# A change to a kernel

A Trainium2 kernel in Tile for eight cores. Each change is traced through the code before it is run; then its result is given, and at the end why.

## The inputs

From the reference program:

~~~python
kernel_name = 'mk_sandwich_d1_jaxref_r8_2f93e9'
_drawn_inputs = setup_float32
def setup_float32(seed: int=0):
    np.random.seed(seed)
    _w = jnp.asarray
    def _L0_attn_setup():
        import math
        import jax, jax.numpy as jnp
        import numpy as np
        N_HEAD = 16
        key = jax.random.key(0)
        k1, k2, k3, k4 = jax.random.split(key, 4)
        B, T, C, R = (4, 256, 128, 64)
        std = 0.02
        return {'hidden_states': jax.random.normal(k1, (B, T, C), dtype=jnp.float32), 'W_basis': jax.random.normal(k2, (R, C), dtype=jnp.float32) * std, 'W_v': jax.random.normal(k3, (C, C), dtype=jnp.float32) * std, 'b_v': jnp.zeros((C,), dtype=jnp.float32), 'W_o': jax.random.normal(k4, (C, C), dtype=jnp.float32) * std, 'b_o': jnp.zeros((C,), dtype=jnp.float32)}
    _L0_attn_in = _L0_attn_setup()
    def _L0_ffn_setup():
        import jax, jax.numpy as jnp
        import numpy as np
        D_IN, D_HID = (128, 512)
        def _ternary(key, shape):
            return jax.random.randint(key, shape, -1, 2).astype(jnp.float32)
        def _tlin(x, w, s):
            return jnp.einsum('bsi,oi->bso', x, w) * s
        key = jax.random.key(0)
        ks = jax.random.split(key, 12)
        inv = lambda fan: 1.0 / np.sqrt(fan).astype(np.float32)
        return {'x': jax.random.normal(ks[0], (4, 256, D_IN), dtype=jnp.float32), 'w1_w': _ternary(ks[1], (D_HID, D_IN)), 'w1_s': jax.random.uniform(ks[2], (D_HID,), dtype=jnp.float32) * inv(D_IN), 'w2_w': _ternary(ks[3], (D_HID, D_IN)), 'w2_s': jax.random.uniform(ks[4], (D_HID,), dtype=jnp.float32) * inv(D_IN), 'h1_w': _ternary(ks[5], (D_HID, D_HID)), 'h1_s': jax.random.uniform(ks[6], (D_HID,), dtype=jnp.float32) * inv(D_HID), 'h2_w': _ternary(ks[7], (D_HID, D_HID)), 'h2_s': jax.random.uniform(ks[8], (D_HID,), dtype=jnp.float32) * inv(D_HID), 'w3_w': _ternary(ks[9], (D_IN, D_HID)), 'w3_s': jax.random.uniform(ks[10], (D_IN,), dtype=jnp.float32) * inv(D_HID)}
    _L0_ffn_in = _L0_ffn_setup()
    _d = {'L0_attn_hidden_states': _L0_attn_in['hidden_states'], 'L0_attn_W_basis': _L0_attn_in['W_basis'], 'L0_attn_W_v': _L0_attn_in['W_v'], 'L0_attn_b_v': _L0_attn_in['b_v'], 'L0_attn_W_o': _L0_attn_in['W_o'], 'L0_attn_b_o': _L0_attn_in['b_o'], 'L0_ffn_w1_w': _L0_ffn_in['w1_w'], 'L0_ffn_w1_s': _L0_ffn_in['w1_s'], 'L0_ffn_w2_w': _L0_ffn_in['w2_w'], 'L0_ffn_w2_s': _L0_ffn_in['w2_s'], 'L0_ffn_h1_w': _L0_ffn_in['h1_w'], 'L0_ffn_h1_s': _L0_ffn_in['h1_s'], 'L0_ffn_h2_w': _L0_ffn_in['h2_w'], 'L0_ffn_h2_s': _L0_ffn_in['h2_s'], 'L0_ffn_w3_w': _L0_ffn_in['w3_w'], 'L0_ffn_w3_s': _L0_ffn_in['w3_s']}
    _x0 = _d['L0_attn_hidden_states']
    _d['L0_attn_hidden_states'] = jax.random.normal(jax.random.fold_in(jax.random.key(0), 1), (8, 1024, 128), dtype=_x0.dtype)
    del _x0
    return _d
def setup_float32(seed=0):
    import zlib
    import numpy as np
    out = dict(_drawn_inputs(seed))
    spreads = {'L0_attn_b_v': (0.0, 0.1), 'L0_attn_b_o': (0.0, 0.1)}
    factors = {}
    for name, (base, spread) in spreads.items():
        noise = np.random.default_rng([zlib.crc32(name.encode()), seed]).standard_normal(out[name].shape)
        drawn = base * np.exp(spread * noise) if base else spread * noise
        out[name] = jnp.asarray(drawn.astype(out[name].dtype))
    for name, factor in factors.items():
        out[name] = (out[name] * factor).astype(out[name].dtype)
    return out
def setup_inputs():
    return {k: jnp.asarray(v).astype(jnp.bfloat16) for k, v in setup_float32(0).items()}
~~~

## The kernel

This version passes the check below.

~~~python
import math
from contextlib import ExitStack
import concourse.bass as bass
import concourse.tile as tile
from concourse import mybir
from concourse.libnrt import PhysicalAddress, get_dma_mask_from_physical, logical_to_physical_core_id
BF = mybir.dt.bfloat16
F32 = mybir.dt.float32
I32 = mybir.dt.int32
ACT = mybir.ActivationFunctionType
ALU = mybir.AluOpType
AX = mybir.AxisListType
ENG = mybir.EngineType
EPS = 1e-5
NEG = -1e30
BASIS_SAFE = 4.0
PIECES = [(0, 4), (4, 6), (6, 7), (7, 8)]
def input_shard_spec():
    rank = ("core_a", "core_b", "hbm")
    spec = {"L0_attn_hidden_states": (rank, None, None)}
    for nm in ("h1", "h2"):
        spec[f"L0_ffn_{nm}_w"] = (rank[1:], rank[0])
        spec[f"L0_ffn_{nm}_s"] = (rank[1:],)
    for nm in ("w1", "w2"):
        spec[f"L0_ffn_{nm}_w"] = (rank[1:], None)
        spec[f"L0_ffn_{nm}_s"] = (rank[1:],)
    return spec
def kernel(tc, ins, outs):
    nc = tc.nc
    x = ins["L0_attn_hidden_states"]
    out = outs[0]
    w = {k[3:]: v for k, v in ins.items()}
    with ExitStack() as es:
        const = es.enter_context(tc.tile_pool(name="const", bufs=1))
        work = es.enter_context(tc.tile_pool(name="work", bufs=4))
        small = es.enter_context(tc.tile_pool(name="small", bufs=8))
        psp = es.enter_context(tc.tile_pool(name="psp", bufs=8, space=bass.MemoryType.PSUM))
        dram = es.enter_context(tc.tile_pool(name="dram", bufs=1, space=bass.MemoryType.DRAM))
        es.enter_context(tc.manual_schedule(engines={ENG.PE, ENG.Activation, ENG.DVE, ENG.Pool, ENG.SP}))
        act, dve = nc.scalar.copy, nc.vector.tensor_copy
        def bank(nm, shape, dt=F32):
            return psp.tile(shape, dt, name=nm, tag="ps")
        x_sb = const.tile([128, 8, 128], BF, name="x_sb")
        xv = x[0].rearrange("(t p) c -> p t c", p=128)
        wb = const.tile([64, 128], BF, name="wb")
        wo = const.tile([128, 128], BF, name="wo")
        wv = const.tile([128, 128], BF, name="wv")
        hn = const.tile([128, 2, 256], BF, name="hn")
        wn = const.tile([128, 2, 128], BF, name="wn")
        w3n = const.tile([128, 512], BF, name="w3n")
        scl = const.tile([128, 4], BF, name="scl")
        vec = {}
        def load_vec(nm):
            vb = const.tile([128, 1], BF, name="vb_" + nm)
            nc.sync.dma_start(out=vb[:], in_=w[nm][:].rearrange("(p t) -> p t", t=1))
            vec[nm] = vb
        nc.scalar.preload_act_table_set("natural_log_exp_and_others")
        nc.sync.dma_start(out=x_sb[:, 0:2, :], in_=xv[:, 0:2, :])
        nc.sync.dma_start(out=x_sb[:, 2:4, :], in_=xv[:, 2:4, :])
        nc.sync.dma_start(out=wb[:], in_=w["attn_W_basis"][:, :])
        nc.sync.dma_start(out=wv[:], in_=w["attn_W_v"][:, :])
        nc.sync.dma_start(out=wo[:], in_=w["attn_W_o"][:, :])
        nc.sync.dma_start(out=x_sb[:, 4:8, :], in_=xv[:, 4:8, :])
        for i, nm in enumerate(("ffn_h1", "ffn_h2", "ffn_w1", "ffn_w2")):
            nc.sync.dma_start(out=scl[:, i:i + 1], in_=w[nm + "_s"][:].rearrange("(p t) -> p t", t=1))
        load_vec("attn_b_v")
        load_vec("attn_b_o")
        for i, nm in enumerate(("ffn_h1", "ffn_h2", "ffn_w1", "ffn_w2")):
            nc.sync.dma_start(out=hn[:, i, :] if i < 2 else wn[:, i - 2, :], in_=w[nm + "_w"][:, :])
        load_vec("ffn_w3_s")
        nc.sync.dma_start(out=w3n[:], in_=w["ffn_w3_w"][:, :])
        mine = const.tile([128, 640], BF, name="mine")
        wall = const.tile([128, 8, 640], BF, name="wall")
        half = nc.scalar.partition_id() // 4
        recvs = [dram.tile([8, (b - a) * 128, 128], BF, name=f"recv{a}") for a, b in PIECES]
        cc = es.enter_context(tc.collective(replica_groups=[list(range(8))], shared_outs=[wall[:]] + [r[:] for r in recvs], sems=1 + len(PIECES)))
        warm = const.tile([128, 512], BF, name="warm")
        nc.vector.memset(warm[:], 0.0)
        ones = const.tile([128, 128], BF, name="ones")
        nc.vector.memset(ones[:], 1.0)
        neg = const.tile([128, 128], BF, name="neg")
        nc.vector.memset(neg[:], -1.0 / 128)
        epst = const.tile([128, 1], F32, name="epst")
        nc.vector.memset(epst[:], EPS)
        mhalf = const.tile([128, 2], F32, name="mhalf")
        nc.vector.memset(mhalf[:], -0.5)
        onef = const.tile([128, 1], F32, name="onef")
        nc.vector.memset(onef[:], 1.0)
        ident = const.tile([128, 128], BF, name="ident")
        nc.gpsimd.affine_select(out=ident[:], in_=ones[:], pattern=[[-1, 128]], compare_op=ALU.is_equal,
                                fill=0.0, base=0, channel_multiplier=1)
        cent = const.tile([128, 128], BF, name="cent")
        nc.gpsimd.affine_select(out=cent[:], in_=neg[:], pattern=[[-1, 128]], compare_op=ALU.not_equal,
                                fill=1.0 - 1.0 / 128, base=0, channel_multiplier=1)
        va = const.tile([128, 8, 130], BF, name="va")
        nc.gpsimd.memset(va[:, :, 128:129], 1.0)
        wps = bank("warmps", [128, 512])
        def keep_warm(n, cols=512):
            for _ in range(n):
                nc.tensor.matmul(wps[:, 0:cols], lhsT=warm[:, 0:128], rhs=warm[:, 0:cols], start=True, stop=True)
        keep_warm(6)
        xT = const.tile([128, 1024], BF, name="xT")
        LT = const.tile([64, 1024], BF, name="LT")
        mv0 = const.tile([128, 8, 2], F32, name="mv0")
        rs0 = const.tile([128, 8], F32, name="rs0")
        lvw = const.tile([128, 192], BF, name="lvw")
        dg = const.tile([128, 8, 128], BF, name="dg")
        def x_stats(t0, t1):
            sts = []
            for t in range(t0, t1):
                st = small.tile([128, 6], F32, name="st0")
                nc.vector.bn_stats(out=st[:], in_=x_sb[:, t, :])
                sts.append(st)
            for t in range(t0, t1):
                nc.vector.bn_aggr(out=mv0[:, t, :], in_=sts[t - t0][:])
        def x_rstd(t0, t1):
            d = rs0[:, t0:t1]
            nc.scalar.activation(out=d, in_=mv0[:, t0:t1, 1], func=ACT.Ln, bias=epst[:])
            nc.scalar.activation(out=d, in_=d, func=ACT.Exp, scale=-0.5)
        def x_diag(t0, t1):
            for t in range(t0, t1):
                nc.vector.tensor_scalar(out=dg[:, t, :], in0=ident[:], scalar1=rs0[:, t:t + 1], scalar2=None, op0=ALU.mult)
        def x_cols(t0, t1):
            ps = bank("xps", [128, 512])
            n = (t1 - t0) * 128
            for u, t in enumerate(range(t0, t1)):
                nc.tensor.matmul(ps[:, u * 128:(u + 1) * 128], lhsT=x_sb[:, t, :], rhs=dg[:, t, :], start=True, stop=True)
            (dve if t0 == 4 else act)(xT[:, t0 * 128:t1 * 128], ps[:, 0:n])
        def latent(t0, t1):
            ps = bank("lps", [64, 512])
            n = (t1 - t0) * 128
            nc.tensor.matmul(ps[:, 0:n], lhsT=lvw[:, 0:64], rhs=xT[:, t0 * 128:t1 * 128], start=True, stop=True)
            nc.scalar.copy(LT[:, t0 * 128:t1 * 128], ps[:, 0:n])
        vps = [None, None]
        def values_bias(c):
            vps[c] = bank("vps", [128, 4, 128])
            for b, m in (("attn_b_v", woT), ("attn_b_o", cent)):
                nc.tensor.matmul(vps[c][:], lhsT=vec[b][:].to_broadcast([128, 128]), rhs=m[:].unsqueeze(1).to_broadcast([128, 4, 128]),
                                 start=b == "attn_b_v", stop=False)
        def values_mm(c):
            for u in range(4):
                t = c * 4 + u
                nc.tensor.matmul(vps[c][:, u, :], lhsT=xT[:, t * 128:(t + 1) * 128], rhs=lvw[:, 64:192], start=False, stop=u == 3)
        aps = bank("aps", [128, 512])
        wbps = bank("wbps", [128, 512])
        woT = const.tile([128, 128], BF, name="woT")
        wbT = const.tile([128, 64], BF, name="wbT")
        junk = const.tile([128, 128], BF, name="junk")
        nm = const.tile([128, 1], F32, name="negm")
        wvc = const.tile([128, 128], BF, name="wvc")
        gram = const.tile([64, 1], F32, name="gram")
        okm = const.tile([1, 1], I32, name="okm")
        def basis_gram():
            nc.tensor.matmul(wbps[0:64, 128:192], lhsT=lvw[:, 0:64], rhs=lvw[:, 0:64], start=True, stop=True)
            nc.scalar.activation(out=junk[0:64, 0:64], in_=wbps[0:64, 128:192], func=ACT.Square, accum_out=gram[:])
        def check_basis():
            nc.tensor.matmul(wbps[0:1, 192:193], lhsT=gram[:], rhs=onef[0:64, :], start=True, stop=True)
            nc.vector.tensor_scalar(out=okm[:], in0=wbps[0:1, 192:193], scalar1=BASIS_SAFE, scalar2=None, op0=ALU.is_le)
        xr = const.tile([128, 8, 128], BF, name="xr")
        xc = const.tile([128, 8, 128], BF, name="xc")
        xrc = const.tile([128, 8, 128], BF, name="xrc")
        xh = const.tile([128, 8, 128], BF, name="xh")
        dsc = const.tile([128, 4, 128], BF, name="dsc")
        def mu_of(c):
            return mv0[:, c * 4:c * 4 + 4, 0].unsqueeze(2).to_broadcast([128, 4, 128])
        def centred_rows(c):
            q = slice(c * 4, c * 4 + 4)
            nc.gpsimd.tensor_tensor(out=xc[:, q, :], in0=x_sb[:, q, :], in1=mu_of(c), op=ALU.subtract)
        def scale_diag():
            nc.gpsimd.tensor_tensor(out=dsc[:], in0=ident[:].unsqueeze(1).to_broadcast([128, 4, 128]),
                                    in1=scl[:].unsqueeze(2).to_broadcast([128, 4, 128]), op=ALU.mult)
        x_stats(0, 2)
        x_rstd(0, 2)
        nc.tensor.matmul(wbps[:, 0:64], lhsT=wb[:], rhs=ident[0:64, 0:64], start=True, stop=True)
        x_stats(2, 4)
        centred_rows(0)
        nc.scalar.activation(out=junk[:], in_=wv[:], func=ACT.Copy, scale=-1.0 / 128, accum_out=nm[:])
        nc.vector.tensor_copy(wbT[:], wbps[:, 0:64])
        x_rstd(2, 4)
        x_diag(0, 2)
        keep_warm(1, 256)
        nc.tensor.matmul(wbps[:, 64:128], lhsT=cent[:], rhs=wbT[:], start=True, stop=True)
        x_cols(0, 2)
        nc.vector.tensor_copy(lvw[:, 0:64], wbps[:, 64:128])
        x_diag(2, 4)
        nc.scalar.activation(out=wvc[:], in_=wv[:], func=ACT.Identity, bias=nm[:])
        nc.tensor.matmul(aps[:, 0:128], lhsT=wo[:], rhs=cent[:], start=True, stop=True)
        keep_warm(1, 384)
        latent(0, 2)
        x_cols(2, 4)
        x_stats(4, 8)
        nc.scalar.copy(woT[:], aps[:, 0:128])
        keep_warm(1, 384)
        x_rstd(4, 8)
        x_diag(4, 8)
        latent(2, 4)
        basis_gram()
        scale_diag()
        nc.tensor.matmul(aps[:, 128:256], lhsT=wvc[:], rhs=woT[:], start=True, stop=True)
        nc.scalar.copy(lvw[:, 64:192], aps[:, 128:256])
        def values(c):
            q = slice(c * 4, c * 4 + 4)
            nc.vector.tensor_copy(va[:, q, 0:128], vps[c][:])
        dw3 = const.tile([128, 128], BF, name="dw3")
        w3T = const.tile([128, 4, 128], BF, name="w3T")
        def share_weights():
            ps = bank("wt", [128, 512])
            for i in range(2):
                for k in range(2):
                    nc.tensor.matmul(ps[:, (i * 2 + k) * 128:(i * 2 + k + 1) * 128], lhsT=hn[:, i, k * 128:(k + 1) * 128], rhs=dsc[:, i, :],
                                     start=True, stop=True)
            pw = bank("wtw", [128, 256])
            for i in range(2):
                nc.tensor.matmul(pw[:, i * 128:(i + 1) * 128], lhsT=wn[:, i, :], rhs=dsc[:, 2 + i, :], start=True, stop=True)
            nc.scalar.copy(mine[:, 0:512], ps[:])
            nc.scalar.copy(mine[:, 512:640], pw[:, bass.ds(half * 128, 128)])
            cc.remote_dma_broadcast_einops(wall[:], mine[:], remote_sem=cc.sems[0], repeat="R p f -> S p R f")
            cc.wait_inc(cc.sems[0], 16, acquire=[wall[:]])
        def hcols(layer, k, o):
            a = layer * 256 + (k % 2) * 128
            return wall[:, (k // 2) * 4 + o, a:a + 128]
        H1, H2 = 0, 1
        def prep_w3(e):
            ps = bank("w3p", [128, 4, 128])
            for i in range(4):
                nc.tensor.matmul(ps[:, i, :], lhsT=w3n[:, i * 128:(i + 1) * 128], rhs=dw3[:], start=True, stop=True)
            e(w3T[:], ps[:])
        pT = const.tile([128, 36 * 128], BF, name="pT")
        GROUPS = [[(0, 0, 1), (1, 0, 2)], [(2, 0, 3)], [(3, 0, 4)], [(4, 0, 4)], [(5, 0, 4)], [(4, 4, 5), (5, 4, 6)],
                  [(6, 0, 4)], [(7, 0, 4)], [(6, 4, 7)], [(7, 4, 8)]]
        pos = {}
        for grp in GROUPS:
            for j, i0, i1 in grp:
                for i in range(i0, i1):
                    pos[j, i] = len(pos) * 128
        def pblk(j, i, n=1):
            return pT[:, pos[j, i]:pos[j, i] + n * 128]
        xT2 = const.tile([128, 1024], BF, name="xT2")
        sall = const.tile([128, 8], F32, name="sall")
        hh = [const.tile([128, 4, 512], BF, name=f"hh{c}") for c in range(2)]
        ys = [None] * 4
        def lcol(t0, t1):
            return LT[:, t0 * 128:t1 * 128]
        def scores(gi):
            sk = bank("sk", [128, 512])
            n = 0
            for j, i0, i1 in GROUPS[gi]:
                for i in range(i0, i1):
                    nc.tensor.matmul(sk[:, n:n + 128], lhsT=lcol(i, i + 1), rhs=lcol(j, j + 1), start=True, stop=True)
                    n += 128
            j, i0, _ = GROUPS[gi][0]
            nc.scalar.activation(out=pblk(j, i0, n // 128), in_=sk[:, 0:n], func=ACT.Exp, scale=0.125)
        def masks(gi):
            for j, i0, i1 in GROUPS[gi]:
                if i1 == j + 1:
                    nc.gpsimd.affine_select(out=pblk(j, j), in_=pblk(j, j), pattern=[[1, 128]], compare_op=ALU.is_ge, fill=0.0, base=0,
                                            channel_multiplier=-1)
        def safe_scores(j, mq, mk):
            m2 = small.tile([128, 2], F32, name="m2")
            nb = (j + 4) // 4
            for b in range(nb):
                i0, i1 = b * 4, min(j + 1, b * 4 + 4)
                sq = bank("sq", [128, 512])
                n = (i1 - i0) * 128
                nc.tensor.matmul(sq[:, 0:n], lhsT=lcol(j, j + 1), rhs=lcol(i0, i1), start=True, stop=i1 <= j)
                if i1 == j + 1:
                    nc.tensor.matmul(sq[:, n - 128:n], lhsT=ident[:], rhs=mq[:], start=False, stop=True)
                nc.vector.tensor_reduce(out=m2[:, b:b + 1], in_=sq[:, 0:n], axis=AX.X, op=ALU.max, negate=True)
            if nb == 2:
                nc.vector.tensor_tensor(out=m2[:, 0:1], in0=m2[:, 0:1], in1=m2[:, 1:2], op=ALU.min)
            dm = work.tile([128, 128], BF, name="dm")
            nc.vector.tensor_scalar(out=dm[:], in0=ident[:], scalar1=m2[:, 0:1], scalar2=None, op0=ALU.mult)
            for b in range(nb):
                i0, i1 = b * 4, min(j + 1, b * 4 + 4)
                sk = bank("sks", [128, 512])
                n = (i1 - i0) * 128
                for i in range(i0, i1):
                    sl = sk[:, (i - i0) * 128:(i - i0 + 1) * 128]
                    nc.tensor.matmul(sl, lhsT=lcol(i, i + 1), rhs=lcol(j, j + 1), start=True, stop=False)
                    nc.tensor.matmul(sl, lhsT=ones[:], rhs=dm[:], start=False, stop=i != j)
                    if i == j:
                        nc.tensor.matmul(sl, lhsT=ident[:], rhs=mk[:], start=False, stop=True)
                nc.scalar.activation(out=pblk(j, i0, i1 - i0), in_=sk[:, 0:n], func=ACT.Exp, scale=0.125)
        def attend(pr):
            if ys[pr] is None:
                ys[pr] = bank("y", [128, 2, 129])
            for u in range(2):
                j = pr * 2 + u
                for i in range(j + 1):
                    nc.tensor.matmul(ys[pr][:, u, :], lhsT=pblk(j, i), rhs=va[:, i, 0:129], start=i == 0, stop=i == j)
        def sums(pr):
            nc.vector.tensor_copy(sall[:, pr * 2:pr * 2 + 2], ys[pr][:, :, 128])
        rsl = [const.tile([128, 2], F32, name=f"rs1{p}") for p in range(4)]
        rsm = [const.tile([128, 2], F32, name=f"rs2{p}") for p in range(4)]
        def pool_rstd(dst, var, eng=None):
            if eng:
                ve = small.tile([128, 2], F32, name="ve")[:, 0:var.shape[-1]]
                eng.tensor_scalar(out=ve, in0=var, scalar1=EPS, scalar2=None, op0=ALU.add)
                var = ve
            nc.gpsimd.tensor_tensor(out=dst, in0=var, in1=mhalf[:, 0:var.shape[-1]], op=ALU.pow)
        def mean_square(dst, src):
            sq = work.tile([128, 128], BF, name="sq")
            nc.scalar.activation(out=sq[:], in_=src, func=ACT.Square, scale=1.0 / math.sqrt(128.0), accum_out=dst)
        def norm1(pr):
            mv = small.tile([128, 2, 2], F32, name="mv1")
            s = sall[:, pr * 2:pr * 2 + 2]
            s2 = small.tile([128, 2], F32, name="s2")
            sts = []
            for u in range(2):
                st = small.tile([128, 6], F32, name="st1")
                nc.vector.bn_stats(out=st[:], in_=ys[pr][:, u, 0:128])
                sts.append(st)
            nc.vector.scalar_tensor_tensor(out=s2[:], in0=s, scalar=EPS, in1=s, op0=ALU.mult, op1=ALU.mult)
            for u in range(2):
                nc.vector.bn_aggr(out=mv[:, u, :], in_=sts[u][:])
            nc.vector.tensor_tensor(out=s2[:], in0=s2[:], in1=mv[:, :, 1], op=ALU.add)
            pool_rstd(rsl[pr][:], s2[:])
        def norm2(pr, by_act):
            var = small.tile([128, 2, 2], F32, name="mv2")
            for u in range(2):
                t = pr * 2 + u
                nc.vector.scalar_tensor_tensor(out=xrc[:, t, :], in0=ys[pr][:, u, 0:128], scalar=rsl[pr][:, u:u + 1], in1=xc[:, t, :],
                                               op0=ALU.mult, op1=ALU.add)
                if by_act:
                    mean_square(var[:, u, 1:2], xrc[:, t, :])
            if not by_act:
                sts = []
                for u in range(2):
                    st = small.tile([128, 6], F32, name="st2")
                    nc.vector.bn_stats(out=st[:], in_=xrc[:, pr * 2 + u, :])
                    sts.append(st)
                for u in range(2):
                    nc.vector.bn_aggr(out=var[:, u, :], in_=sts[u][:])
            pool_rstd(rsm[pr][:], var[:, :, 1], nc.gpsimd if by_act else nc.vector)
        def normed_rows(pr, eng):
            for u in range(2):
                t = pr * 2 + u
                if eng == "dve":
                    nc.vector.tensor_scalar(out=xh[:, t, :], in0=xrc[:, t, :], scalar1=rsm[pr][:, u:u + 1], scalar2=None, op0=ALU.mult)
                else:
                    nc.gpsimd.tensor_tensor(out=xh[:, t, :], in0=xrc[:, t, :], in1=rsm[pr][:, u:u + 1].to_broadcast([128, 128]), op=ALU.mult)
        def normed_cols(pr, eng):
            tp = bank("tp", [128, 256], BF)
            for u in range(2):
                nc.tensor.transpose(tp[:, u * 128:(u + 1) * 128], xh[:, pr * 2 + u, :], ident[:])
            eng(xT2[:, pr * 256:(pr + 1) * 256], tp[:])
        def residual_rows(c):
            q = slice(c * 4, c * 4 + 4)
            nc.gpsimd.tensor_tensor(out=xr[:, q, :], in0=xrc[:, q, :], in1=mu_of(c), op=ALU.add)
        def glu(c):
            cols = slice(c * 512, (c + 1) * 512)
            for o in range(4):
                p1 = bank("p1", [128, 512])
                nc.tensor.matmul(p1[:], lhsT=wall[:, o, 512:640], rhs=xT2[:, cols], start=True, stop=True)
                g = work.tile([128, 512], BF, name="g")
                nc.scalar.activation(out=g[:], in_=p1[:], func=ACT.Silu)
                p2 = bank("p2", [128, 512])
                nc.tensor.matmul(p2[:], lhsT=wall[:, 4 + o, 512:640], rhs=xT2[:, cols], start=True, stop=True)
                nc.vector.tensor_tensor(out=hh[c][:, o, :], in0=p2[:], in1=g[:], op=ALU.mult)
        scores(0)
        masks(0)
        scores(1)
        masks(1)
        scores(2)
        masks(2)
        x_cols(4, 8)
        values_bias(0)
        values_mm(0)
        values(0)
        latent(4, 8)
        check_basis()
        values_bias(1)
        values_mm(1)
        attend(0)
        sums(0)
        norm1(0)
        keep_warm(1, 256)
        attend(1)
        sums(1)
        norm1(1)
        share_weights()
        scores(3)
        norm2(0, False)
        scores(4)
        scores(5)
        masks(5)
        values(1)
        scores(6)
        flag = nc.values_load(okm[0:1, 0:1], engines=[ENG.PE, ENG.Activation, ENG.DVE, ENG.Pool, ENG.SP], min_val=0, max_val=1)
        scores(7)
        norm2(1, False)
        scores(8)
        masks(8)
        scores(9)
        masks(9)
        attend(2)
        normed_rows(0, "dve")
        attend(3)
        with tc.If(flag == 0):
            mq = const.tile([128, 128], BF, name="mq")
            nc.gpsimd.memset(mq[:], 0.0)
            mk = const.tile([128, 128], BF, name="mk")
            nc.gpsimd.affine_select(out=mk[:], in_=mq[:], pattern=[[1, 128]], compare_op=ALU.is_ge,
                                    fill=NEG, base=0, channel_multiplier=-1)
            nc.gpsimd.affine_select(out=mq[:], in_=mq[:], pattern=[[-1, 128]], compare_op=ALU.is_ge,
                                    fill=NEG, base=0, channel_multiplier=1)
            for pr in range(4):
                for u in range(2):
                    safe_scores(pr * 2 + u, mq, mk)
                attend(pr)
            for pr in range(2):
                sums(pr)
                norm1(pr)
                norm2(pr, False)
            normed_rows(0, "dve")
        nc.scalar.preload_act_table_set("silu_and_others")
        normed_cols(0, dve)
        normed_rows(1, "dve")
        normed_cols(1, dve)
        sums(2)
        sums(3)
        centred_rows(1)
        nc.gpsimd.tensor_tensor(out=dw3[:], in0=cent[:], in1=vec["ffn_w3_s"][:].to_broadcast([128, 128]), op=ALU.mult)
        norm1(2)
        norm1(3)
        residual_rows(0)
        o_sb = const.tile([128, 8, 128], BF, name="o_sb")
        a1 = [const.tile([128, 4, 512], BF, name=f"a1{c}") for c in range(2)]
        a2 = [const.tile([128, 4, 512], BF, name=f"a2{c}") for c in range(2)]
        def hidden_mm(src, wT, o, c0, n):
            p = bank("p", [128, 512])
            for k in range(4):
                nc.tensor.matmul(p[:, 0:n], lhsT=hcols(wT, k, o), rhs=src[:, k, c0:c0 + n], start=k == 0, stop=k == 3)
            return p
        def hidden_act(p, dst, o, c0, n):
            nc.scalar.activation(out=dst[:, o, c0:c0 + n], in_=p[:, 0:n], func=ACT.Gelu)
        def hidden(src, wT, dst, c0, n):
            for o in range(4):
                hidden_act(hidden_mm(src, wT, o, c0, n), dst, o, c0, n)
        xr2 = const.tile([128, 6, 128], BF, name="xr2")
        def regroup(t0, t1):
            rows = dram.tile([(t1 - t0) * 128, 128], BF, name=f"rows{t0}")
            nc.sync.dma_start(out=rows[:, :].rearrange("(t p) c -> p t c", p=128), in_=xr[:, t0:t1, :])
            nc.sync.dma_start(out=xr2[:, t0:t1, :], in_=rows[:, :].rearrange("(p u) c -> p u c", p=128))
        def project(t0, t1, piece):
            z = bank("z", [128, 2, 128])
            p0, p1 = piece
            n = p1 - p0
            c = p0 // 4
            a = (p0 % 4) * 128
            for i, t in enumerate(range(t0, t1)):
                for k in range(4):
                    nc.tensor.matmul(z[:, i, :], lhsT=a2[c][:, k, a:a + n * 128][:, t - p0::n], rhs=w3T[:, k, :], start=k == 0, stop=k == 3)
            return z, t0, t1, small.tile([128, 2], F32, name="rs3")
        def stats3(*zs):
            for z, t0, t1, rs in zs:
                n = t1 - t0
                mv = small.tile([128, 2, 2], F32, name="mv3")
                sts = []
                for i in range(n):
                    st = small.tile([128, 6], F32, name="st3")
                    nc.vector.bn_stats(out=st[:], in_=z[:, i, :])
                    sts.append(st)
                for i in range(n):
                    nc.vector.bn_aggr(out=mv[:, i, :], in_=sts[i][:])
                pool_rstd(rs[:, 0:n], mv[:, 0:n, 1], nc.vector)
        def rows3(zr):
            z, t0, t1, rs = zr
            for i, t in enumerate(range(t0, t1)):
                nc.vector.scalar_tensor_tensor(out=o_sb[:, t, :], in0=z[:, i, :], scalar=rs[:, i:i + 1], in1=(xr2 if t < 6 else xr)[:, t, :], op0=ALU.mult, op1=ALU.add)
        def masks_to_root():
            tot = 0
            root = logical_to_physical_core_id(0, 0)
            for r in range(1, 8):
                tot += bin(get_dma_mask_from_physical(logical_to_physical_core_id(r, 0), root)).count("1")
            return tot
        arrivals = masks_to_root()
        def send(pi):
            t0, t1 = PIECES[pi]
            recv = recvs[pi]
            ptc = lambda a: a.rearrange("(p u) c -> p u c", p=128)
            for arm in tc.SwitchCoreId([ENG.Pool, ENG.SP], n=128):
                rank = arm.logical % 8
                if rank:
                    phys = logical_to_physical_core_id(arm.logical - rank, 0)
                    pa = PhysicalAddress.from_phys(phys)
                    cc.remote_dma(ptc(recv[rank]), o_sb[:, t0:t1, :], remote_sem=cc.sems[1 + pi], pid=pa.pnc, routing_id=pa.rid,
                                  dma_engine_mask=get_dma_mask_from_physical(arm.pa.phys, phys))
                else:
                    nc.sync.dma_start(out=ptc(out[0][t0 * 128:t1 * 128, :]), in_=o_sb[:, t0:t1, :])
                    if pi == 0:
                        cc.wait_entry_barrier(synchronizes=[r[:] for r in recvs])
                    cc.wait_inc(cc.sems[1 + pi], arrivals, acquire=[recv[:]])
                    blocks = lambda a: a.rearrange("r (b q) c -> r b (q c)", q=16)
                    nc.sync.dma_start(out=blocks(out[1:8, t0 * 128:t1 * 128, :]), in_=blocks(recv[1:8, :, :]))
        regroup(0, 4)
        glu(0)
        norm2(2, True)
        norm2(3, True)
        normed_rows(2, "dve")
        normed_rows(3, "dve")
        prep_w3(act)
        hidden(hh[0], H1, a1[0], 0, 512)
        normed_cols(2, dve)
        normed_cols(3, dve)
        glu(1)
        residual_rows(1)
        hidden(a1[0], H2, a2[0], 0, 512)
        regroup(4, 6)
        hidden(hh[1], H1, a1[1], 0, 256)
        zs = project(0, 2, (0, 4)), project(2, 4, (0, 4))
        stats3(*zs)
        hidden(a1[1], H2, a2[1], 0, 256)
        rows3(zs[0])
        rows3(zs[1])
        send(0)
        hidden(hh[1], H1, a1[1], 256, 256)
        z4 = project(4, 6, (4, 6))
        stats3(z4)
        hidden(a1[1], H2, a2[1], 256, 128)
        rows3(z4)
        send(1)
        hidden(a1[1], H2, a2[1], 384, 128)
        z6 = project(6, 7, (6, 7))
        stats3(z6)
        z7 = project(7, 8, (7, 8))
        stats3(z7)
        rows3(z6)
        send(2)
        rows3(z7)
        send(3)
~~~

## The check

Each version is built for the chip and then run in the instruction-level simulator with its race detector on. The run must end, and the outputs must be finite and agree with the reference within bounds. A version can fail by a data race, a semaphore race, a deadlock, NaN or inf, wrong values, a read of memory that it has not written, or a refusal by the build. The simulator fills memory that was never written with NaN and refuses most reads of bytes that still belong to an earlier tile. Tile gives a tile its slot at its first write; tiles of one tag take their slots in the order in which the code first writes them, while other ready work may be reordered; a deadlock over slots is found when the kernel is built.

## Change 1, to the kernel above

~~~diff
--- before.py
+++ after.py
@@ -94,8 +94,8 @@
                                 fill=1.0 - 1.0 / 128, base=0, channel_multiplier=1)
         va = const.tile([128, 8, 130], BF, name="va")
         nc.gpsimd.memset(va[:, :, 128:129], 1.0)
-        wps = bank("warmps", [128, 512])
         def keep_warm(n, cols=512):
+            wps = bank("warmps", [128, 512])
             for _ in range(n):
                 nc.tensor.matmul(wps[:, 0:cols], lhsT=warm[:, 0:128], rhs=warm[:, 0:cols], start=True, stop=True)
         keep_warm(6)
@@ -255,12 +255,11 @@
                 if i1 == j + 1:
                     nc.gpsimd.affine_select(out=pblk(j, j), in_=pblk(j, j), pattern=[[1, 128]], compare_op=ALU.is_ge, fill=0.0, base=0,
                                             channel_multiplier=-1)
-        def safe_scores(j, mq, mk):
+        def safe_scores(j, mq, mk, sq, sk):
             m2 = small.tile([128, 2], F32, name="m2")
             nb = (j + 4) // 4
             for b in range(nb):
                 i0, i1 = b * 4, min(j + 1, b * 4 + 4)
-                sq = bank("sq", [128, 512])
                 n = (i1 - i0) * 128
                 nc.tensor.matmul(sq[:, 0:n], lhsT=lcol(j, j + 1), rhs=lcol(i0, i1), start=True, stop=i1 <= j)
                 if i1 == j + 1:
@@ -272,7 +271,6 @@
             nc.vector.tensor_scalar(out=dm[:], in0=ident[:], scalar1=m2[:, 0:1], scalar2=None, op0=ALU.mult)
             for b in range(nb):
                 i0, i1 = b * 4, min(j + 1, b * 4 + 4)
-                sk = bank("sks", [128, 512])
                 n = (i1 - i0) * 128
                 for i in range(i0, i1):
                     sl = sk[:, (i - i0) * 128:(i - i0 + 1) * 128]
@@ -281,13 +279,13 @@
                     if i == j:
                         nc.tensor.matmul(sl, lhsT=ident[:], rhs=mk[:], start=False, stop=True)
                 nc.scalar.activation(out=pblk(j, i0, i1 - i0), in_=sk[:, 0:n], func=ACT.Exp, scale=0.125)
-        def attend(pr):
+        def attend(pr, lo=0, hi=8):
             if ys[pr] is None:
                 ys[pr] = bank("y", [128, 2, 129])
             for u in range(2):
                 j = pr * 2 + u
-                for i in range(j + 1):
-                    nc.tensor.matmul(ys[pr][:, u, :], lhsT=pblk(j, i), rhs=va[:, i, 0:129], start=i == 0, stop=i == j)
+                for i in range(lo, min(j + 1, hi)):
+                    nc.tensor.matmul(ys[pr][:, u, :], lhsT=pblk(j, i), rhs=va[:, i, 0:129], start=u == 0 and i == 0, stop=u == 1 and i == j)
         def sums(pr):
             nc.vector.tensor_copy(sall[:, pr * 2:pr * 2 + 2], ys[pr][:, :, 128])
         rsl = [const.tile([128, 2], F32, name=f"rs1{p}") for p in range(4)]
@@ -367,35 +365,34 @@
         values_bias(0)
         values_mm(0)
         values(0)
+        share_weights()
         latent(4, 8)
-        check_basis()
-        values_bias(1)
-        values_mm(1)
         attend(0)
         sums(0)
         norm1(0)
-        keep_warm(1, 256)
+        values_bias(1)
+        values_mm(1)
         attend(1)
         sums(1)
         norm1(1)
-        share_weights()
+        check_basis()
         scores(3)
         norm2(0, False)
         scores(4)
         scores(5)
         masks(5)
-        values(1)
         scores(6)
         flag = nc.values_load(okm[0:1, 0:1], engines=[ENG.PE, ENG.Activation, ENG.DVE, ENG.Pool, ENG.SP], min_val=0, max_val=1)
         scores(7)
-        norm2(1, False)
+        keep_warm(1, 512)
         scores(8)
         masks(8)
         scores(9)
         masks(9)
-        attend(2)
-        normed_rows(0, "dve")
-        attend(3)
+        norm2(1, False)
+        keep_warm(1, 512)
+        attend(2, 0, 4)
+        attend(3, 0, 4)
         with tc.If(flag == 0):
             mq = const.tile([128, 128], BF, name="mq")
             nc.gpsimd.memset(mq[:], 0.0)
@@ -404,19 +401,24 @@
                                     fill=NEG, base=0, channel_multiplier=-1)
             nc.gpsimd.affine_select(out=mq[:], in_=mq[:], pattern=[[-1, 128]], compare_op=ALU.is_ge,
                                     fill=NEG, base=0, channel_multiplier=1)
+            sq, sk = bank("sq", [128, 512]), bank("sks", [128, 512])
             for pr in range(4):
                 for u in range(2):
-                    safe_scores(pr * 2 + u, mq, mk)
-                attend(pr)
+                    safe_scores(pr * 2 + u, mq, mk, sq, sk)
+                attend(pr, 0, 4)
             for pr in range(2):
                 sums(pr)
                 norm1(pr)
                 norm2(pr, False)
-            normed_rows(0, "dve")
         nc.scalar.preload_act_table_set("silu_and_others")
+        normed_rows(0, "dve")
+        values(1)
         normed_cols(0, dve)
         normed_rows(1, "dve")
+        attend(2, 4)
+        attend(3, 4)
         normed_cols(1, dve)
+        keep_warm(1, 512)
         sums(2)
         sums(3)
         centred_rows(1)
@@ -427,16 +429,23 @@
         o_sb = const.tile([128, 8, 128], BF, name="o_sb")
         a1 = [const.tile([128, 4, 512], BF, name=f"a1{c}") for c in range(2)]
         a2 = [const.tile([128, 4, 512], BF, name=f"a2{c}") for c in range(2)]
-        def hidden_mm(src, wT, o, c0, n):
-            p = bank("p", [128, 512])
-            for k in range(4):
-                nc.tensor.matmul(p[:, 0:n], lhsT=hcols(wT, k, o), rhs=src[:, k, c0:c0 + n], start=k == 0, stop=k == 3)
-            return p
-        def hidden_act(p, dst, o, c0, n):
-            nc.scalar.activation(out=dst[:, o, c0:c0 + n], in_=p[:, 0:n], func=ACT.Gelu)
+        def hidden_mm(src, wT, order, c0, n):
+            ps = {}
+            for o, k in order:
+                if o not in ps:
+                    ps[o] = bank("p", [128, 512])
+                nc.tensor.matmul(ps[o][:, 0:n], lhsT=hcols(wT, k, o), rhs=src[:, k, c0:c0 + n], start=k == 0, stop=k == 3)
+            return ps
+        def hidden_act(ps, dst, c0, n):
+            for o, p in ps.items():
+                nc.scalar.activation(out=dst[:, o, c0:c0 + n], in_=p[:, 0:n], func=ACT.Gelu)
+        def by_out(*outs_):
+            return [(o, k) for o in outs_ for k in range(4)]
+        def by_in(outs_, ks=range(4)):
+            return [(o, k) for k in ks for o in outs_]
         def hidden(src, wT, dst, c0, n):
             for o in range(4):
-                hidden_act(hidden_mm(src, wT, o, c0, n), dst, o, c0, n)
+                hidden_act(hidden_mm(src, wT, by_out(o), c0, n), dst, c0, n)
         xr2 = const.tile([128, 6, 128], BF, name="xr2")
         def regroup(t0, t1):
             rows = dram.tile([(t1 - t0) * 128, 128], BF, name=f"rows{t0}")
@@ -475,24 +484,39 @@
                 tot += bin(get_dma_mask_from_physical(logical_to_physical_core_id(r, 0), root)).count("1")
             return tot
         arrivals = masks_to_root()
+        def rows_of(a):
+            return a.rearrange("(p u) c -> p u c", p=128)
         def send(pi):
             t0, t1 = PIECES[pi]
-            recv = recvs[pi]
-            ptc = lambda a: a.rearrange("(p u) c -> p u c", p=128)
-            for arm in tc.SwitchCoreId([ENG.Pool, ENG.SP], n=128):
+            for arm in tc.SwitchCoreId([ENG.Pool], n=128):
                 rank = arm.logical % 8
                 if rank:
                     phys = logical_to_physical_core_id(arm.logical - rank, 0)
                     pa = PhysicalAddress.from_phys(phys)
-                    cc.remote_dma(ptc(recv[rank]), o_sb[:, t0:t1, :], remote_sem=cc.sems[1 + pi], pid=pa.pnc, routing_id=pa.rid,
+                    cc.remote_dma(rows_of(recvs[pi][rank]), o_sb[:, t0:t1, :], remote_sem=cc.sems[1 + pi], pid=pa.pnc, routing_id=pa.rid,
                                   dma_engine_mask=get_dma_mask_from_physical(arm.pa.phys, phys))
-                else:
-                    nc.sync.dma_start(out=ptc(out[0][t0 * 128:t1 * 128, :]), in_=o_sb[:, t0:t1, :])
-                    if pi == 0:
+        def store_own(pi):
+            t0, t1 = PIECES[pi]
+            nc.sync.dma_start(out=rows_of(out[0][t0 * 128:t1 * 128, :]), in_=o_sb[:, t0:t1, :])
+        def store_others(pi):
+            t0, t1 = PIECES[pi]
+            blocks = lambda a: a.rearrange("r (b q) c -> r b (q c)", q=16)
+            cc.wait_inc(cc.sems[1 + pi], arrivals, acquire=[recvs[pi][:]])
+            nc.sync.dma_start(out=blocks(out[1:8, t0 * 128:t1 * 128, :]), in_=blocks(recvs[pi][1:8, :, :]))
+        def collect(*pieces):
+            for arm in tc.SwitchCoreId([ENG.Pool, ENG.SP], n=128):
+                if arm.logical % 8 == 0:
+                    if 0 in pieces:
+                        store_own(0)
                         cc.wait_entry_barrier(synchronizes=[r[:] for r in recvs])
-                    cc.wait_inc(cc.sems[1 + pi], arrivals, acquire=[recv[:]])
-                    blocks = lambda a: a.rearrange("r (b q) c -> r b (q c)", q=16)
-                    nc.sync.dma_start(out=blocks(out[1:8, t0 * 128:t1 * 128, :]), in_=blocks(recv[1:8, :, :]))
+                        store_others(0)
+                    else:
+                        store_own(1)
+                        store_others(1)
+                        store_own(2)
+                        store_own(3)
+                        store_others(2)
+                        store_others(3)
         regroup(0, 4)
         glu(0)
         norm2(2, True)
@@ -500,12 +524,16 @@
         normed_rows(2, "dve")
         normed_rows(3, "dve")
         prep_w3(act)
-        hidden(hh[0], H1, a1[0], 0, 512)
+        ps = hidden_mm(hh[0], H1, by_in((0, 1)), 0, 512)
+        hidden_act(ps, a1[0], 0, 512)
+        hidden_act(hidden_mm(hh[0], H1, by_out(2), 0, 512), a1[0], 0, 512)
+        ps3 = hidden_mm(hh[0], H1, by_out(3), 0, 512)
         normed_cols(2, dve)
         normed_cols(3, dve)
         glu(1)
         residual_rows(1)
-        hidden(a1[0], H2, a2[0], 0, 512)
+        hidden_act(ps3, a1[0], 0, 512)
+        hidden_act(hidden_mm(a1[0], H2, by_in(range(4)), 0, 512), a2[0], 0, 512)
         regroup(4, 6)
         hidden(hh[1], H1, a1[1], 0, 256)
         zs = project(0, 2, (0, 4)), project(2, 4, (0, 4))
@@ -520,6 +548,7 @@
         hidden(a1[1], H2, a2[1], 256, 128)
         rows3(z4)
         send(1)
+        collect(0)
         hidden(a1[1], H2, a2[1], 384, 128)
         z6 = project(6, 7, (6, 7))
         stats3(z6)
@@ -529,3 +558,4 @@
         send(2)
         rows3(z7)
         send(3)
+        collect(1, 2, 3)
~~~

### Trace

1. The diff, hunk by hunk.
- `keep_warm` takes a fresh `warmps` bank per call (tag `ps`, 8 slots).
- `safe_scores` receives `sq` and `sk`, one bank each for the whole `If`.
- `attend` gains `lo`, `hi`, and `start` only at `u == 0 and i == 0`.
- `share_weights`, `values_bias(1)`, `values_mm(1)`, `check_basis`, `norm2(1)`, `values(1)` and `normed_rows(0)` move; `attend(2)` and `attend(3)` split at block 4.
- `hidden_mm` takes an order of (o, k) and returns a dict of banks.
- `send` keeps only the remote DMA; `store_own`, `store_others` and `collect` hold rank 0's work.
- The tail uses `by_in`, delays `ps3`'s Gelu, and calls `collect(0)` and `collect(1, 2, 3)`.

2. `keep_warm`: does a bank that is never read come back? Its only accesses are PE matmuls, so its release follows the last of them. Any next owner of a `ps` slot is first written by PE as well. The old single `wps` pinned a slot for most of the kernel, so the pool gains room.

3. `safe_scores` with shared banks. For j=4, nb is 2: b=0 writes `sq[:, 0:512]`, the DVE reduces it into `m2[:, 0:1]`, then b=1 writes `sq[:, 0:128]`. Does the second write overrun the reduce? It is one tile, and Tile tracks write-after-read, so PE waits for the DVE. `sk` is held likewise by the Exp. Each reduce and Exp reads only `0:n`, written in that trip. For j=0, n=128, and the mask matmul adds to those same columns. No column is read unwritten.

4. `attend` with one start per bank. `ys[pr]` is [128, 2, 129] fp32, 1032 bytes, in one 2 KiB bank. For pr=0: u=0, i=0 starts and writes columns 0..128; u=1, i=0 has no start and writes columns 129..257. Does that add to old data? The Trainium skill's PSUM page says that a first matmul clears the bits of the whole bank over the quadrants it writes, and that a later matmul without the flag overwrites where the bit is clear. All 128 partitions are covered, so u=1, i=0 overwrites and i=1 adds. The columns are disjoint, as that page asks.

5. The split. `attend(2, 0, 4)`: j=4 and j=5 both run i=0..3. `attend(2, 4)`: j=4 runs i=4, j=5 runs i=4, 5, with stop at i=5. `attend(3, 0, 4)` runs i=0..3 twice; `attend(3, 4)` runs 4..6 for j=6 and 4..7 for j=7. Each (j, i) occurs once.
   Could another start hit the bank between the halves? `tp`, `sq` and `sk` are other live tiles, and two live tiles never share a bank. With the `If` taken, `attend(2, 0, 4)` on a chip starts the bank again from i=0, discarding the earlier half, and the later half adds once. For pr=0 and 1, `hi=4` covers all i up to j=3. The sums come out whole with the `If` not taken.

6. `values(1)` now follows the `If`. Who reads `va[:, 4:8, 0:128]` before it? `attend(0)` and `attend(1)` reach i=3; the split halves and the arm stop at 3. The first reader is `attend(2, 4)`, after the copy. Column 128 comes from the early memset.

7. Slots around the `If`. Live at `attend(3, 0, 4)`: `vps[1]`, y0, y1, y2, y3, five; the remaining three rotate among `sk` and `warmps`, freed by earlier Exps or PE. `wbps` ends at `check_basis`. Inside the arm `sq` and `sks` make seven. After it `tp` and `warmps` need slots: y0, y1 and `vps[1]` are finished by then, and `values(1)` precedes `normed_cols(0)` while waiting on nothing later. No bank waits on an instruction behind it.

8. Moved statistics. `normed_rows(0)` needs `xrc` and `rsm[0]`; `norm2(0)` wrote both before the `If`, and the arm rewrites both. `norm2(1)` runs before the `If`, and `normed_rows(1)` after it. `check_basis` writes `okm` before `values_load`. Its start at `wbps[0:1, 192:193]` clears bits in a bank where no sum is open.

9. `share_weights` earlier. Its inputs are `hn`, `wn` and `dsc`; the DMAs and `scale_diag` are issued earlier. Can `cc.wait_inc(cc.sems[0], 16, ...)` lock the eight cores? It follows each core's own broadcast, whose inputs are ACT copies of PE products. None needs the later `pool_rstd` of `norm1(0)`, so every core reaches its broadcast. Readers of `wall` start at `glu(0)`, after the acquire.

10. Hidden layers. `by_in((0, 1))` gives (0,0),(1,0),(0,1)...: two banks, start at k=0 and stop at k=3 in each, so interleaving does not clear the other sum. `ps3` stays open across `glu(1)`; its Gelu sits behind glu(1)'s Silus on ACT, which wait on PE matmuls needing slots. One slot pinned leaves seven, recycled by Silu and DVE; y2 and y3 ended at `norm2`. Then `by_in(range(4))` takes four banks; its k=3 matmuls read `a1[0][:, 3, :]`, written by `ps3`'s Gelu, which ACT issues first and which waits on nothing from these matmuls.

11. Sends. For rank 3, piece 1: `recvs[1][3]` is written from `o_sb[:, 4:6, :]` with `sems[2]`, after `rows3(z4)`. On rank 0, `collect(0)` stores piece 0, passes the entry barrier, and waits `sems[1]` to `arrivals`. Could rank 0 hold the senders? Senders never run `wait_inc` on `sems[1..4]`, and their `send(0)` precedes `collect(0)`. Rank 0's later `pool_rstd` only waits longer.
   Pieces 1 to 3 wait on `sems[2]`, `sems[3]` and `sems[4]`, one wait each, all after the single barrier naming every `recvs`. Are the `out` rows disjoint? Row 0 comes from `store_own`, rows 1..7 from `store_others`, in token ranges 0:512, 512:768, 768:896 and 896:1024. `o_sb` tiles are not rewritten after being sent.

12. `send` switches only Pool. Is `cc.remote_dma` issued there? Its body is not printed; the arm holds no `nc.sync` line any more, and `collect` keeps SP for its stores. Rank 0's arm in `send` is now empty; how the builder treats that is also not printed, and nothing shown makes it a fault.

13. Weighing. No printed line gives a failure. The riskiest new access is the second half of `attend(2)` and `attend(3)` onto a bank left open, closed by `start=u == 0 and i == 0` and by the placement of `values(1)`. The residual doubt is the unprinted handling of the narrowed switch. The forecast is that it passes.

Verdict before the run: it passes the check (chance of passing: 82 in 100).

### Result

The version passed the check.

## Why change 1 passed

A near version deadlocked:

~~~text
concourse.bass_interp.DeadlockException: Deadlock detected!
Tile sq_489 (needed by I-478, BassTileConditionalBlock from kernel.py::398) is waiting for a slot of tag 'ps' of pool 'psp' (bufs=8); only 6 of that tag's slots are held (by vps_347, warmps_171, y_331, y_354, y_460, y_469), but this control-flow block can't start until as many are free as its body uses.
If the tiles on a line above must be live at the same time, raise bufs= for their tag or give some of them another tag.
Core 0, ins I-738, InstLoadActFuncSet from kernel.py::414 deadlocked waiting for instruction I-478, BassTileConditionalBlock from kernel.py::398 to start in instruction I-738
[cut]
~~~

From that version to this one:

~~~diff
--- before.py
+++ after.py
@@ -95,6 +95,6 @@
         va = const.tile([128, 8, 130], BF, name="va")
         nc.gpsimd.memset(va[:, :, 128:129], 1.0)
-        wps = bank("warmps", [128, 512])
         def keep_warm(n, cols=512):
+            wps = bank("warmps", [128, 512])
             for _ in range(n):
                 nc.tensor.matmul(wps[:, 0:cols], lhsT=warm[:, 0:128], rhs=warm[:, 0:cols], start=True, stop=True)
@@ -256,10 +256,9 @@
                     nc.gpsimd.affine_select(out=pblk(j, j), in_=pblk(j, j), pattern=[[1, 128]], compare_op=ALU.is_ge, fill=0.0, base=0,
                                             channel_multiplier=-1)
-        def safe_scores(j, mq, mk):
+        def safe_scores(j, mq, mk, sq, sk):
             m2 = small.tile([128, 2], F32, name="m2")
             nb = (j + 4) // 4
             for b in range(nb):
                 i0, i1 = b * 4, min(j + 1, b * 4 + 4)
-                sq = bank("sq", [128, 512])
                 n = (i1 - i0) * 128
                 nc.tensor.matmul(sq[:, 0:n], lhsT=lcol(j, j + 1), rhs=lcol(i0, i1), start=True, stop=i1 <= j)
@@ -273,5 +272,4 @@
             for b in range(nb):
                 i0, i1 = b * 4, min(j + 1, b * 4 + 4)
-                sk = bank("sks", [128, 512])
                 n = (i1 - i0) * 128
                 for i in range(i0, i1):
@@ -288,5 +286,5 @@
                 j = pr * 2 + u
                 for i in range(lo, min(j + 1, hi)):
-                    nc.tensor.matmul(ys[pr][:, u, :], lhsT=pblk(j, i), rhs=va[:, i, 0:129], start=i == 0, stop=i == j)
+                    nc.tensor.matmul(ys[pr][:, u, :], lhsT=pblk(j, i), rhs=va[:, i, 0:129], start=u == 0 and i == 0, stop=u == 1 and i == j)
         def sums(pr):
             nc.vector.tensor_copy(sall[:, pr * 2:pr * 2 + 2], ys[pr][:, :, 128])
@@ -404,7 +402,8 @@
             nc.gpsimd.affine_select(out=mq[:], in_=mq[:], pattern=[[-1, 128]], compare_op=ALU.is_ge,
                                     fill=NEG, base=0, channel_multiplier=1)
+            sq, sk = bank("sq", [128, 512]), bank("sks", [128, 512])
             for pr in range(4):
                 for u in range(2):
-                    safe_scores(pr * 2 + u, mq, mk)
+                    safe_scores(pr * 2 + u, mq, mk, sq, sk)
                 attend(pr, 0, 4)
             for pr in range(2):
~~~

The most fragile place is the bank count at `with tc.If(flag == 0):`. `values(1)` now stands after it, so `vps[1]` stays live across the block together with the four `ys` banks: five of the eight slots of tag `ps`.

The deciding rule comes from the message: the block "can't start until as many are free as its body uses". In the near version six slots were held, by `vps_347`, `warmps_171` and four `y` tiles. Two were free, and the body needed more. `warmps_171` was the single `wps`, which a later `keep_warm` still wrote. The need was three or four: the first printed kernel, whose arm takes its `sq` and `sks` banks in the same way, held only the four `ys` there, since its last `keep_warm` comes before `attend(1)`, and it built.

Two edits cure this. `wps = bank("warmps", [128, 512])` inside `keep_warm` lets each bank go after its own matmuls, so five are held. `sq, sk = bank("sq", [128, 512]), bank("sks", [128, 512])` leaves the body two tiles. Five and two make seven. Whether either edit alone suffices is not run.

The deadlock also hid a second fault, not run. With `start=i == 0`, the start for u=1 clears the whole bank's bits (the Trainium skill's PSUM page). Then u=0's i=4 matmul in the second half would overwrite its partial sum. `start=u == 0 and i == 0` prevents that. Unsplit, u=0 had finished before u=1 started.

On a chip. No chip run of this version is shown, and a pass in the simulator leaves that open.

The trace in hindsight. The forecast was right. Step 7 decided it, with step 2: five banks live at the `If`, two more in the arm, seven of eight. Those holders match the message once `warmps_171` is gone. Steps 4 and 5 close the PSUM accumulation correctly with the `If` not taken.

Step 11 is false in "Rank 0's later `pool_rstd` only waits longer", as far as it rests on the counts: by default `cc.wait_inc` executes nothing and holds no engine, and the later access to `recvs[pi]` waits. How `wait_entry_barrier` holds an engine is not printed.

Step 2 is false in "pinned a slot for most of the kernel": in the first printed kernel the last `keep_warm` comes before `attend(1)`, so `wps` was free well before the `If`. A single `wps` reaches across the `If` only with the later `keep_warm` calls, as in the near version.

Step 12 rested on unprinted builder behaviour; the pass settles that the narrowed switch and the empty rank 0 arm build and run in the simulator.

To carry over. When a read of a PSUM tile moves past a Tile `If`, count the tag's slots still held at the block and add what its body uses. When two accumulations in one bank are split, check that no second start falls between the halves.
